# A change to a kernel

A Trainium2 kernel in raw Bass. Each change is traced through the code before it is run; then its result is given, and at the end why.

## The inputs

From the reference program:

~~~python
kernel_name = 'mk_seq_preln_d2_jaxref_r8_551a5b'
~~~

The reference program's inputs, by name, type and shape:

~~~text
L0_attn_x: float32 [4, 512, 128]
L0_attn_norm_m_w: float32 [128]
L0_attn_in_proj_w: float32 [512, 128]
L0_attn_conv_w: float32 [256, 1, 4]
L0_attn_conv_b: float32 [256]
L0_attn_x_proj_w: float32 [33, 256]
L0_attn_dt_w: float32 [256, 1]
L0_attn_dt_b: float32 [256]
L0_attn_A_log: float32 [256, 16]
L0_attn_D_skip: float32 [256]
L0_attn_out_proj_w: float32 [128, 256]
L0_attn_norm_attn_w: float32 [128]
L0_attn_q_w: float32 [128, 128]
L0_attn_k_w: float32 [64, 128]
L0_attn_v_w: float32 [64, 128]
L0_attn_o_w: float32 [128, 128]
L0_attn_norm_ffn_w: float32 [128]
L0_attn_gate_w: float32 [341, 128]
L0_attn_up_w: float32 [341, 128]
L0_attn_down_w: float32 [128, 341]
L0_ffn_W_fc: float32 [512, 128]
L0_ffn_ln_w: float32 [512]
L0_ffn_ln_b: float32 [512]
L0_ffn_W_proj: float32 [128, 512]
L1_attn_W_in: float32 [128, 512]
L1_attn_conv_w: float32 [4, 1, 256]
L1_attn_conv_b: float32 [256]
L1_attn_W_x: float32 [256, 96]
L1_attn_W_dt: float32 [64, 256]
L1_attn_b_dt: float32 [256]
L1_attn_A_log: float32 [256, 16]
L1_attn_D: float32 [256]
L1_attn_W_out: float32 [256, 128]
L1_ffn_router_w: float32 [128, 8]
L1_ffn_router_b: float32 [8]
L1_ffn_w1: float32 [8, 128, 1024]
L1_ffn_w2: float32 [8, 512, 128]
~~~

## The kernel

This version passes the check below. Parts that the changes do not touch are left out, as marked.

~~~python
from contextlib import ExitStack
import concourse.bass as bass
from concourse import mybir
P = 128
F32 = mybir.dt.float32
BF16 = mybir.dt.bfloat16
ALU = mybir.AluOpType
ACT = mybir.ActivationFunctionType
AX = mybir.AxisListType
LN_EPS = 1e-5
RMS_EPS = 1e-6
QUANT_EPS = 1e-6
N_HEADS = 4
EXP_LN = "natural_log_exp_and_others"
HBUF = 3
CBUF = 3
YLAG = 3
PER = {}
SETUP_DONE = []
def build(nc, d, sorted_rows, out):
    SEQS, D, T = d["xT"].shape
    TAPS = d["m0_cw"].shape[2]
    STATE = d["m0_Alog"].shape[2]
    HALVES = d["m0_Alog"].shape[0]
    FFN_H = d["gateT"].shape[1]
    FB = (FFN_H + P - 1) // P
    FFN_ROWS = [min(P, FFN_H - P * j) for j in range(FB)]
    MH = d["fcT"].shape[1] // P
    E = d["w1"].shape[0]
    MOE_H = d["w2"].shape[1]
    MB = MOE_H // P
    QB = T // P
    HD = D // N_HEADS
    SCALE = float(HD) ** -0.5
    BCR = 2 * STATE
    G = SEQS * QB
    NT = d["blank"].shape[0] // P
    ROW = d["blank"].shape[1]
    MEAN, RSTD, PROB, TOKEN = D, D + 1, D + 2, D + 3
    DTR = {0: 1, 1: d["m1_dtT"].shape[0]}
    assert D == P and T == 512 and HALVES == 2
    with ExitStack() as ctx:
        def sb(name, shape, dt=F32):
            return ctx.enter_context(nc.sbuf_tensor(name, shape, dt))
        bank = ctx.enter_context(nc.psum_tensor("bank", [P, 8, T], F32))
        sems = {}
        def new_sem(name, per=1, uses=("",)):
            handle = ctx.enter_context(nc.semaphore(name))
            for i, use in enumerate(uses):
                sems[use + name] = handle
                PER[use + name] = per * len(uses)
                BEFORE[use + name] = per * i
        ident = sb("ident", [P, P])
# ... lines 54 to 69 left out
        M = []
# ... lines 71 to 92 left out
        projb = sb("projb", [P, 1])
        router = sb("router", [P, E])
        router_b = sb("router_b", [P, E])
        w1 = sb("w1", [P, E, 2 * MOE_H])
        w2 = sb("w2", [P, E, MB, D])
        xin = sb("xin", [P, T])
        xl = sb("xl", [P, T])
        xn = [sb(f"xn{m}", [P, T]) for m in range(2)]
        rstd_m = sb("rstd_m", [P, T])
        xs_sets = [sb(f"xs{i}", [P, HALVES, T]) for i in range(2)]
        zs_sets = [sb(f"zs{i}", [P, HALVES, T]) for i in range(2)]
        dt_rows = sb("dt_rows", [DTR[1], T])
        parts = sb("parts", [3 * BCR, T], BF16)
        mid = sb("mid", [BCR, T], BF16)
        delta = sb("delta", [P, HALVES, T])
        du = sb("du", [P, HALVES, T])
        yd = du
        dbu = sb("dbu", [P, 2, HALVES, T])
        hst = sb("hst", [P, HBUF, HALVES, T])
        sp_abs, sp_max = hst[:, 0], hst[:, 1]
        hc = sb("hc", [P, 4, HALVES, T])
        csb = sb("csb", [P, CBUF, T])
        rest = csb[0:BCR, 0, :]
        xkeep = sb("xkeep", [P, T])
        h0 = sb("h0", [P, T])
        nrm = sb("nrm", [P, T])
        rstd_d = sb("rstd_d", [P, T])
        qs = sb("qs", [P, T])
        ks = sb("ks", [P, T])
        vs = sb("vs", [P, QB, D])
        nmax = sb("nmax", [P, N_HEADS * QB])
        psums = sb("psums", [P, QB, N_HEADS])
        rsums = sb("rsums", [P, QB, N_HEADS])
        attT = qs
        h1 = sb("h1", [P, T])
        gs = sb("gs", [P, 4, T])
        gc = sb("gc", [P, 4, T])
        prob, probT = gs, gc
        x1 = sb("x1", [P, T])
        att = x1[:].rearrange("p (j n) -> p j n", j=QB)
        x2 = sb("x2", [P, T])
        x3 = sb("x3", [P, SEQS, T])
        router_c = sb("router_c", [P, E])
        carved = [0]
        def in_gc(*dims):
            size = 1
            for n in dims:
                size *= n
            at = carved[0]
            carved[0] += size
            flat_tile = gc[:].rearrange("p j t -> p (j t)")[:, at:at + size]
            return flat_tile.rearrange("p (a b) -> p a b", b=dims[1]) if len(dims) == 2 else flat_tile
# ... lines 145 to 164 left out
        target = sb("target", [P, 2], mybir.dt.uint32)
        trows = hc[:].rearrange("p a h t -> p (a h t)")[:, 0:G * ROW].rearrange("p (g w) -> p g w", w=ROW)
        srows = hc[:].rearrange("p a h t -> p (a h t)")[:, 0:NT * ROW].rearrange("p (g w) -> p g w", w=ROW)
        nrow = gs[:, 0, 0:2 * D].rearrange("p (s n) -> p s n", s=2)
        xT = gs[:, 1, 0:2 * P].rearrange("p (s n) -> p s n", s=2)
        orow = gs[:, 2, 0:2 * D].rearrange("p (s n) -> p s n", s=2)
        es, ey, eyT = delta, du, xs_sets[0]
        absr = sb("absr", [P, 2])
        thr = sb("thr", [P, 4])
        qtmp, qtmp2 = gs[:, 0], gs[:, 1]
        MBANK, DBANK = 0, 6
        TILES = N_HEADS * QB
        for name, per in (
                ("first_loaded", 0), ("early_loaded", 0), ("late_loaded", 0), ("w_loaded", 0), ("setup_dve", 0), ("setup_act", 0), ("setup_pe", 0),
                ("x_loaded", 16), ("even_stored", 16), ("odd_stored", 16), ("xkeep", 1),
                ("ln_centered", 1), ("ln_squared", 1), ("ln_var", 1), ("ln_logged", 1), ("ln_rstd", 1), ("ln_done", 1),
                ("rms_squared", 1), ("rms_var", 1), ("rms_logged", 1), ("rms_rstd", 1), ("rms_done", 1),
                ("dn_squared", 1), ("dn_var", 1), ("dn_logged", 1), ("dn_rstd", 1), ("dn_done", 1), ("dn_centered", 1),
                ("raw", 2), ("tap", TAPS * HALVES), ("z", 2), ("xs", 2), ("zs", 2), ("proj", 1), ("dtrows", 1),
                ("hi", 1), ("rest", 1), ("mid", 1), ("midcopy", 1), ("lo", 1), ("dtp", 2),
                ("spabs", 2), ("spmax", 2), ("spexp", 1), ("spln", 1), ("delta", 1), ("du", 1),
                ("bbc", STATE), ("cbc", STATE), ("dA", 2 * STATE), ("ccopy", STATE),
                ("dbu", STATE), ("scan", 2 * STATE), ("hc", STATE), ("yacc", STATE),
                ("yd", 2), ("yg", 2), ("out", 1), ("res", 1),
                ("q_mm", 1), ("k_mm", 1), ("v_mm", 1), ("q_copy", 1), ("k_copy", 1), ("v_copy", 1),
                ("score", TILES), ("smax", TILES), ("prob", TILES), ("probT_mm", TILES),
                ("probT", TILES), ("pv", TILES), ("pv_copy", TILES), ("recip", 1), ("att", 1), ("attT_mm", 1),
                ("attT", 1), ("o_mm", 1), ("h1", 1),
                ("gate_mm", FB), ("up_mm", FB), ("gs", FB), ("gu", FB), ("down_mm", 1),
                ("ffn_res", 1), ("x1", 1),
                ("fc_mm", MH), ("gelu", MH), ("gmean", 1), ("gcen", MH), ("gsq", MH), ("pj_mm", 1), ("pj_scaled", 1),
                ("x2", 1),
("router_mm", 1), ("router_c", 1), ("xrow_mm", SEQS), ("xrow", SEQS), ("logit_mm", 1), ("stats", G),
                ("meanvar", G), ("mlog", 1), ("rstd", 1), ("lscaled", 1), ("lbiased", 1), ("lmax", 1), ("lsub", 1),
                ("lexp", 1), ("lsum", 1), ("eqm", 1), ("cand", 1), ("first", 1), ("onehot", 1), ("count_mm", 1),
                ("route", 0), ("rows_made", 0), ("row_of", 1), ("experts", 1), ("scattered", 16), ("blanked", 16),
                ("srows_first", 16), ("srows_rest", 16),
                ("nrow", 1), ("xT_mm", 1), ("xT", 1), ("ea_mm", 1), ("eg_mm", 1), ("es", 1), ("ey", 1),
                ("eyT_mm", 1), ("eyT", 1), ("down_e", 1), ("target", 1), ("orow", 1)):
            PER[name] = per
            sems[name] = ctx.enter_context(nc.semaphore(name))
        def nth(i, name, k=1):
            return i * PER[name] + k
        STORED = ("even_stored", "odd_stored")
        FIRST_TILES = 4
        HEAD = 6
        SIDE_STEPS = HEAD + STATE
        TILE0 = 3
        def set_of(c, m):
            return c % 2 if isinstance(c, int) else 1 - m
        def xl_of(c):
            return x2 if isinstance(c, int) and c == 1 else xl
        def seq(t, k):
            return t[:, k, :] if isinstance(k, int) else t[:, bass.ds(k, 1), :].rearrange("p o t -> p (o t)")
        first = [(dst[:], d[key]) for dst, key in ((center, "center"), (mean_d, "mean_d"), (norm_m, "norm_m"))]
        def weights_of(m):
            return [(M[m]["win"][:], d[f"m{m}_win"]), (M[m]["cw"][:], d[f"m{m}_cw"]),
                    (M[m]["cb"][:], d[f"m{m}_cb"]),
                    (M[m]["A"][:], d[f"m{m}_Alog"].rearrange("h p n -> p h n")),
                    (M[m]["wx"][:], d[f"m{m}_wx"].rearrange("(h p) n -> p h n", p=P)),
                    (M[m]["wdt"][:], d[f"m{m}_dtT"]),
                    (M[m]["db"][:], d[f"m{m}_db"]),
                    (M[m]["dskip"][:], d[f"m{m}_D"]),
                    (M[m]["wo"][:], d[f"m{m}_wo"].rearrange("(h p) n -> p h n", p=P))]
# ... lines 229 to 236 left out
        for j, rows in enumerate(FFN_ROWS):
# ... lines 238 to 245 left out
            def load_x(k):
                sp.dma_start(xin[:], d["xT"][bass.ds(k, 1), :, :].rearrange("o p t -> (o p) t")) \
                    .then_inc(sems["x_loaded"], 16)
# ... lines 249 to 268 left out
        def _(pool):
            def ff_side(k, step):
                if step == 7:
                    pool.wait_ge(sems["ffn_res"], nth(k, "ffn_res"))
                    pool.tensor_tensor(x1[:], nrm[:], xkeep[:], ALU.add).then_inc(sems["x1"], 1)
            def mamba(c, side):
                for step in range(HEAD):
                    side(step)
                for n in range(STATE):
                    side(HEAD + n)
                    pool.wait_ge(sems["scan"], nth(c, "scan", 2 * n + 2))
                    pool.wait_ge(sems["ccopy"], nth(c, "ccopy", n + 1))
                    if n >= 4:
                        pool.wait_ge(sems["yacc"], nth(c, "yacc", n - 3))
                    pool.tensor_tensor(hc[:, n % 4], hst[:, n % HBUF],
                                       csb[:, n % CBUF:n % CBUF + 1, :].to_broadcast([P, HALVES, T]),
                                       ALU.mult).then_inc(sems["hc"], 1)
            mamba(0, lambda step: None)
            mamba(1, lambda step: None)
# ... lines 288 to 307 left out
        def _(act):
            def exp_A_log(m):
                act.activation(M[m]["A"][:], M[m]["A"][:], ACT.Exp).then_inc(sems["setup_act"], 1)
            act.preload_act_table_set(EXP_LN)
            act.wait_ge(sems["setup_dve"], 1)
            def inverse_root(norm, i, var_bank, eps, tile):
                act.wait_ge(sems[norm + "_var"], nth(i, norm + "_var"))
                act.activation(tile[:], bank[:, var_bank, :], ACT.Ln, bias=eps[:]).then_inc(sems[norm + "_logged"], 1)
                act.wait_ge(sems[norm + "_logged"], nth(i, norm + "_logged"))
                act.activation(tile[:], tile[:], ACT.Exp, scale=-0.5).then_inc(sems[norm + "_rstd"], 1)
            def head_square(c, centered=0):
                act.wait_ge(sems["ln_centered"], nth(c, "ln_centered"))
                act.activation(rstd_m[:], bank[:, centered, :], ACT.Square).then_inc(sems["ln_squared"], 1)
            def head_norm(c, m, k):
                inverse_root("ln", c, 1, eps_ln, rstd_m)
                if m == 0:
                    act.wait_ge(sems["ln_done"], nth(c, "ln_done"))
                    act.activation(rstd_m[:], xl_of(c)[:], ACT.Square).then_inc(sems["rms_squared"], 1)
                    inverse_root("rms", k, 1, eps_rms, rstd_m)
            def head_silu(c, m):
                xs, zs = xs_sets[set_of(c, m)], zs_sets[set_of(c, m)]
                for h in range(HALVES):
                    act.wait_ge(sems["tap"], nth(c, "tap", HALVES * (TAPS - 1) + h + 1))
                    act.activation(xs[:, h], dbu[:, 0, h], ACT.Silu, bias=M[m]["cb"][:, h:h + 1]) \
                        .then_inc(sems["xs"], 1)
                for h in range(HALVES):
                    act.wait_ge(sems["z"], nth(c, "z", h + 1))
                    act.activation(zs[:, h], bank[:, DBANK + h, :], ACT.Silu).then_inc(sems["zs"], 1)
                act.preload_act_table_set(EXP_LN)
            def mamba(c, m, side, follower=None):
                def norm_ahead(step):
                    if follower and follower[1] == 0:
                        if step == 3:
                            head_square(follower[0], 4)
                        if step == 4:
                            inverse_root("ln", follower[0], 5, eps_ln, rstd_m)
                        if step == 5:
                            act.wait_ge(sems["ln_done"], nth(follower[0], "ln_done"))
                            act.activation(rstd_m[:], xl_of(follower[0])[:], ACT.Square) \
                                .then_inc(sems["rms_squared"], 1)
                        if step == 7:
                            inverse_root("rms", follower[2], 5, eps_rms, rstd_m)
                w = M[m]
                bc0 = 0 if m == 0 else DTR[1]
                dt0 = BCR if m == 0 else 0
                act.wait_ge(sems["proj"], nth(c, "proj"))
                act.activation(dt_rows[0:DTR[m], :], bank[dt0:dt0 + DTR[m], 0, :], ACT.Copy) \
                    .then_inc(sems["dtrows"], 1)
                act.activation(parts[0:BCR, :], bank[bc0:bc0 + BCR, 0, :], ACT.Copy).then_inc(sems["hi"], 1)
                side(0)
                act.wait_ge(sems["mid"], nth(c, "mid"))
                act.activation(parts[BCR:2 * BCR, :], mid[:], ACT.Copy).then_inc(sems["midcopy"], 1)
                for h in range(HALVES):
                    act.wait_ge(sems["dtp"], nth(c, "dtp", h + 1))
                    act.activation(sp_abs[:, h], bank[:, 2 + h, :], ACT.Abs, bias=w["db"][:, h:h + 1]) \
                        .then_inc(sems["spabs"], 1)
                act.wait_ge(sems["spabs"], nth(c, "spabs", 2))
                act.activation(sp_abs[:], sp_abs[:], ACT.Exp, scale=-1.0).then_inc(sems["spexp"], 1)
                act.wait_ge(sems["spexp"], nth(c, "spexp"))
                act.activation(sp_abs[:], sp_abs[:], ACT.Ln, bias=one_col[:]).then_inc(sems["spln"], 1)
                side(1)
                for step in range(2, HEAD):
                    norm_ahead(step)
                    side(step)
                act.wait_ge(sems["delta"], nth(c, "delta"))
                act.wait_ge(sems["spmax"], nth(c, "spmax", 2))
                for n in range(STATE):
                    act.wait_ge(sems["cbc"], nth(c, "cbc", n + 1))
                    if n >= CBUF:
                        act.wait_ge(sems["hc"], nth(c, "hc", n - CBUF + 1))
                    act.activation(csb[:, n % CBUF], bank[:, 1, :], ACT.Copy).then_inc(sems["ccopy"], 1)
                    for h in range(HALVES):
                        if n >= 1:
                            act.wait_ge(sems["scan"], nth(c, "scan", 2 * n - 1 + h))
                        act.activation(bank[:, 2 + h, :], delta[:, h], ACT.Exp,
                                       scale=w["A"][:, h, n:n + 1]).then_inc(sems["dA"], 1)
                    if follower and follower[1] == 1 and n == STATE - 1:
                        head_square(follower[0])
                    side(HEAD + n)
                    norm_ahead(HEAD + n)
                if follower:
                    if follower[1] == 1:
                        head_norm(*follower)
                    head_silu(follower[0], follower[1])
            def keep_x():
                act.activation(xkeep[:], xin[:], ACT.Copy).then_inc(sems["xkeep"], 1)
            def attention_side(k, step):
                if step == 0:
                    act.wait_ge(sems["res"], nth(side_res(k), "res"))
                    act.activation(rstd_d[:], h0[:], ACT.Square).then_inc(sems["dn_squared"], 1)
                    if not (isinstance(k, int) and k == 0):
                        keep_x()
                    inverse_root("dn", 4 * k, DBANK + 1, eps_rms, rstd_d)
                if step == 1:
                    act.wait_ge(sems["q_mm"], nth(k, "q_mm"))
                    act.activation(qs[:], bank[:, DBANK, :], ACT.Copy, scale=SCALE).then_inc(sems["q_copy"], 1)
                if step == 2:
                    act.wait_ge(sems["v_mm"], nth(k, "v_mm"))
                    act.activation(vs[:], bank[:, DBANK, :].rearrange("p (j n) -> p j n", j=QB), ACT.Copy) \
                        .then_inc(sems["v_copy"], 1)
                i = step - TILE0 - 2
                if 0 <= i < TILES:
                    keys = P * (i % QB + 1)
                    act.wait_ge(sems["probT_mm"], nth(k, "probT_mm", i + 1))
                    if i >= 2:
                        act.wait_ge(sems["pv"], nth(k, "pv", i - 1))
                    act.activation(probT[:, i % 2, 0:keys], bank[:, DBANK + i % 2, 0:keys], ACT.Copy) \
                        .then_inc(sems["probT"], 1)
                i = step - TILE0 - 1
                if 0 <= i < TILES:
                    h, j = i // QB, i % QB
                    keys = P * (j + 1)
                    act.wait_ge(sems["smax"], nth(k, "smax", i + 1))
                    if i >= 2:
                        act.wait_ge(sems["probT_mm"], nth(k, "probT_mm", i - 1))
                    act.activation(prob[:, i % 2, 0:keys], bank[:, DBANK + i % 2, 0:keys], ACT.Exp,
                                   bias=nmax[:, i:i + 1], accum_out=psums[:, j, h:h + 1]) \
                        .then_inc(sems["prob"], 1)
                i = step - TILE0 - 2
                if 0 <= i < TILES:
                    h, j = i // QB, i % QB
                    act.wait_ge(sems["pv"], nth(k, "pv", i + 1))
                    act.activation(att[:, j, HD * h:HD * h + HD], bank[:, DBANK + i % 2, 0:HD], ACT.Copy) \
                        .then_inc(sems["pv_copy"], 1)
                if step == SIDE_STEPS - 1:
                    act.wait_ge(sems["attT_mm"], nth(k, "attT_mm"))
                    act.activation(attT[:], bank[:, DBANK, :], ACT.Copy).then_inc(sems["attT"], 1)
            def ff_side(k, step):
                if step == 0:
# ... lines 437 to 461 left out
            def side_res(k):
                return 0 if isinstance(k, int) and k == 0 else 2 * k - 1
            def beside_attention(k, follower):
                mamba(2 * k, 1, lambda step: attention_side(k, step), follower)
            def beside_ff(k):
                mamba(2 * k + 1, 0, lambda step: ff_side(k, step), (2 * k + 2, 1, k))
# ... lines 468 to 493 left out
            act.wait_ge(sems["router_mm"], 1)
            act.activation(router_c[:], bank[:, 4, 0:E], ACT.Copy).then_inc(sems["router_c"], 1)
            act.wait_ge(sems["res"], nth(2 * SEQS - 1, "res"))
            for b in range(SEQS):
                act.wait_ge(sems["xrow_mm"], nth(0, "xrow_mm", b + 1))
                act.activation(trows[:, QB * b:QB * b + QB, 0:D], bank[:, b, :].rearrange("p (j n) -> p j n", n=D),
                               ACT.Copy).then_inc(sems["xrow"], 1)
            act.wait_ge(sems["meanvar"], nth(0, "meanvar", G))
            act.activation(trows[:, :, RSTD], meanvar[:, :, 1], ACT.Ln, bias=eps_ln[:]).then_inc(sems["mlog"], 1)
            act.wait_ge(sems["mlog"], 1)
            act.activation(trows[:, :, RSTD], trows[:, :, RSTD], ACT.Exp, scale=-0.5).then_inc(sems["rstd"], 1)
            act.wait_ge(sems["lsub"], 1)
            act.activation(le[:], lg[:], ACT.Exp).then_inc(sems["lexp"], 1)
            def turned(i, s):
                act.wait_ge(sems["xT_mm"], nth(i, "xT_mm"))
                act.activation(xT[:, s], bank[:, 0, 0:P], ACT.Copy).then_inc(sems["xT"], 1)
            def silu_of(i, s, reused):
                act.wait_ge(sems["ea_mm"], nth(i, "ea_mm"))
                if reused:
                    act.wait_ge(sems["ey"], nth(i - 2, "ey"))
                act.activation(es[:, s], bank[:, 1 + s, :], ACT.Silu).then_inc(sems["es"], 1)
            def hidden_turned(i, s, reused):
                act.wait_ge(sems["eyT_mm"], nth(i, "eyT_mm"))
                if reused:
                    act.wait_ge(sems["down_e"], nth(i - 2, "down_e"))
                act.activation(eyT[:, s], bank[:, 5, :], ACT.Copy).then_inc(sems["eyT"], 1)
            turned(0, 0)
            for i in range(2):
# ... lines 522 to 537 left out
        def _(dve):
# ... lines 539 to 542 left out
            def convolve(c, m):
                for k in reversed(range(TAPS)):
                    back = TAPS - 1 - k
                    for h in range(HALVES):
                        weight = M[m]["cw"][:, h, k:k + 1]
                        if back == 0:
                            dve.wait_ge(sems["raw"], nth(c, "raw", h + 1))
                            dve.tensor_scalar(dbu[:, 0, h], bank[:, 2 + h, :], weight, None, ALU.mult) \
                                .then_inc(sems["tap"], 1)
                        else:
                            dve.wait_ge(sems["tap"], nth(c, "tap", HALVES * (back - 1) + h + 1))
                            dve.scalar_tensor_tensor(dbu[:, 0, h, back:], bank[:, 2 + h, 0:T - back], weight,
                                                     dbu[:, 0, h, back:], ALU.mult, ALU.add).then_inc(sems["tap"], 1)
            def minus_A(m):
                dve.wait_ge(sems["setup_act"], m + 1)
                dve.tensor_scalar(M[m]["A"][:], M[m]["A"][:], -1.0, None, ALU.mult)
# ... lines 559 to 561 left out
                def step_done(ins):
                    ins.then_inc(sems["setup_dve"], 1)
                    last[0] += 1
                    dve.wait_ge(sems["setup_dve"], last[0])
# ... lines 566 to 579 left out
            def head_ln(c, m, centered=0):
                dve.wait_ge(sems["ln_rstd"], nth(c, "ln_rstd"))
                dve.tensor_tensor(xl_of(c)[:] if m == 0 else xn[1][:], bank[:, centered, :], rstd_m[:], ALU.mult) \
                    .then_inc(sems["ln_done"], 1)
            def head_rms(c, m, k):
                if m == 0:
                    dve.wait_ge(sems["rms_rstd"], nth(k, "rms_rstd"))
                    dve.scalar_tensor_tensor(xn[0][:], xl_of(c)[:], norm_m[:], rstd_m[:], ALU.mult, ALU.mult) \
                        .then_inc(sems["rms_done"], 1)
            def mamba(c, m, k, side, follower=None):
                def norm_ahead(step):
                    if follower and follower[1] == 0:
                        if step == 4:
                            head_ln(follower[0], 0, 4)
# ... lines 594 to 610 left out
                dve.wait_ge(sems["spln"], nth(c, "spln"))
                dve.tensor_tensor(delta[:], sp_max, sp_abs, ALU.add).then_inc(sems["delta"], 1)
                dve.wait_ge(sems["delta"], nth(c, "delta"))
                dve.tensor_tensor(du[:], delta[:], xs[:], ALU.mult).then_inc(sems["du"], 1)
                dve.wait_ge(sems["du"], nth(c, "du"))
                def input_of(n):
                    dve.wait_ge(sems["bbc"], nth(c, "bbc", n + 1))
                    dve.tensor_tensor(dbu[:, n % 2], du[:], bank[:, 0:1, :].to_broadcast([P, HALVES, T]),
                                      ALU.mult).then_inc(sems["dbu"], 1)
                input_of(0)
                for step in range(2, HEAD):
                    norm_ahead(step)
                    side(step)
                for n in range(STATE):
                    norm_ahead(HEAD + n)
                    side(HEAD + n)
                    if n + 1 < STATE:
                        if n >= 1:
                            dve.wait_ge(sems["scan"], nth(c, "scan", 2 * n))
                        input_of(n + 1)
                    dve.wait_ge(sems["dbu"], nth(c, "dbu", n + 1))
                    if n >= HBUF:
                        dve.wait_ge(sems["hc"], nth(c, "hc", n - HBUF + 1))
                    for h in range(HALVES):
                        dve.wait_ge(sems["dA"], nth(c, "dA", 2 * n + h + 1))
                        dve.tensor_tensor_scan(hst[:, n % HBUF, h], bank[:, 2 + h, :], dbu[:, n % 2, h],
                                               0.0, ALU.mult, ALU.add).then_inc(sems["scan"], 1)
                    if n == 1 and follower and follower[1] == 0:
                        head_rms(*follower)
                if follower:
                    if follower[1] == 1:
                        head_ln(*follower[:2])
                    convolve(*follower[:2])
                dve.wait_ge(sems["yacc"], nth(c, "yacc", STATE))
                for h in range(HALVES):
                    dve.scalar_tensor_tensor(yd[:, h], xs[:, h], w["dskip"][:, h:h + 1], bank[:, 4 + h, :],
                                             ALU.mult, ALU.add).then_inc(sems["yd"], 1)
                for h in range(HALVES):
                    dve.wait_ge(sems["yd"], nth(c, "yd", h + 1))
                    dve.tensor_tensor(yd[:, h], yd[:, h], zs[:, h], ALU.mult).then_inc(sems["yg"], 1)
                dve.wait_ge(sems["out"], nth(c, "out"))
                dst, res = (h0[:], xl_of(c)[:]) if m == 0 else (seq(x3, k), x2[:])
                dve.tensor_tensor(dst, bank[:, 1, :], res, ALU.add).then_inc(sems["res"], 1)
            def attention_side(k, step):
                if step == 0:
                    dve.wait_ge(sems["dn_rstd"], nth(4 * k, "dn_rstd"))
                    dve.scalar_tensor_tensor(nrm[:], h0[:], norm_a[:], rstd_d[:], ALU.mult, ALU.mult) \
                        .then_inc(sems["dn_done"], 1)
                if step == 1:
                    dve.wait_ge(sems["k_mm"], nth(k, "k_mm"))
                    dve.tensor_copy(ks[:], bank[:, DBANK + 1, :]).then_inc(sems["k_copy"], 1)
                i = step - TILE0 - 1
                if 0 <= i < TILES:
                    keys = P * (i % QB + 1)
                    dve.wait_ge(sems["score"], nth(k, "score", i + 1))
                    dve.tensor_reduce(nmax[:, i:i + 1], bank[:, DBANK + i % 2, 0:keys], AX.X, ALU.max,
                                      negate=True).then_inc(sems["smax"], 1)
                if step == SIDE_STEPS - 1:
                    dve.wait_ge(sems["prob"], nth(k, "prob", TILES))
                    dve.reciprocal(rsums[:], psums[:]).then_inc(sems["recip"], 1)
                    dve.wait_ge(sems["recip"], nth(k, "recip"))
                    dve.wait_ge(sems["pv_copy"], nth(k, "pv_copy", TILES))
                    heads = x1[:].rearrange("p (j n) -> p j n", n=HD)
                    dve.tensor_tensor(heads, heads, rsums[:].rearrange("p j h -> p (j h)").unsqueeze(2)
                                      .to_broadcast([P, QB * N_HEADS, HD]), ALU.mult).then_inc(sems["att"], 1)
                    dve.wait_ge(sems["o_mm"], nth(k, "o_mm"))
                    dve.tensor_tensor(h1[:], bank[:, DBANK + 1, :], h0[:], ALU.add).then_inc(sems["h1"], 1)
            def ff_side(k, step):
                if step == 0:
                    dve.wait_ge(sems["dn_rstd"], nth(4 * k + 1, "dn_rstd"))
                    dve.scalar_tensor_tensor(nrm[:], h1[:], norm_f[:], rstd_d[:], ALU.mult, ALU.mult) \
                        .then_inc(sems["dn_done"], 1)
                if step == 6:
                    for j, rows in enumerate(FFN_ROWS):
                        dve.wait_ge(sems["gs"], nth(k, "gs", j + 1))
                        dve.wait_ge(sems["up_mm"], nth(k, "up_mm", j + 1))
                        dve.tensor_tensor(gc[0:rows, j], gs[0:rows, j], bank[0:rows, DBANK + (j + 1) % 2, :],
                                          ALU.mult).then_inc(sems["gu"], 1)
                if step == 7:
                    dve.wait_ge(sems["down_mm"], nth(k, "down_mm"))
                    dve.tensor_tensor(nrm[:], bank[:, DBANK, :], h1[:], ALU.add).then_inc(sems["ffn_res"], 1)
                if step == 10:
                    dve.wait_ge(sems["dn_rstd"], nth(4 * k + 2, "dn_rstd"))
                    dve.tensor_tensor(nrm[:], bank[:, DBANK, :], rstd_d[:], ALU.mult).then_inc(sems["dn_done"], 1)
                if step in (15, 16):
                    dve.wait_ge(sems["gmean"], nth(k, "gmean"))
# ... lines 697 to 699 left out
                if step == 20:
                    dve.wait_ge(sems["pj_mm"], nth(k, "pj_mm"))
                    dve.wait_ge(sems["dn_rstd"], nth(4 * k + 3, "dn_rstd"))
                    dve.tensor_tensor(h1[:], bank[:, DBANK, :], rstd_d[:], ALU.mult).then_inc(sems["pj_scaled"], 1)
                if step == 21:
                    dve.wait_ge(sems["pj_scaled"], nth(k, "pj_scaled"))
                    dve.scalar_tensor_tensor(x2[:], h1[:], projb[:], x1[:], ALU.add, ALU.add) \
                        .then_inc(sems["x2"], 1)
            def beside_attention(k, follower):
                mamba(2 * k, 1, k - 1, lambda step: attention_side(k, step), follower)
            def beside_ff(k):
                mamba(2 * k + 1, 0, k + 1, lambda step: ff_side(k, step), (2 * k + 2, 1, k))
# ... lines 712 to 736 left out
            for g in range(G):
                if g % QB == 0:
                    dve.wait_ge(sems["xrow"], nth(0, "xrow", g // QB + 1))
                dve.bn_stats(stats[:, g, :], trows[:, g, 0:D]).then_inc(sems["stats"], 1)
            for g in range(G):
# ... lines 742 to 760 left out
            dve.scalar_tensor_tensor(cand[:], lg[:], 0.0, eminus[:].unsqueeze(1).to_broadcast([P, G, E]),
                                     ALU.is_ge, ALU.mult).then_inc(sems["cand"], 1)
            dve.wait_ge(sems["cand"], 1)
            dve.tensor_reduce(first_of[:], cand[:], AX.X, ALU.min).then_inc(sems["first"], 1)
            dve.wait_ge(sems["first"], 1)
            dve.tensor_tensor(onehot[:], eminus[:].unsqueeze(2).to_broadcast([P, E, G]),
                              first_of[:].unsqueeze(1).to_broadcast([P, E, G]), ALU.is_equal).then_inc(sems["onehot"], 1)
            dve.wait_ge(sems["lexp"], 1)
            dve.tensor_reduce(lsum[:], le[:], AX.X, ALU.add).then_inc(sems["lsum"], 1)
            dve.wait_ge(sems["lsum"], 1)
            dve.reciprocal(trows[:, :, PROB], lsum[:]).then_inc(sems["rows_made"], 1)
            step = [0]
            def routed(ins):
                ins.then_inc(sems["route"], 1)
                step[0] += 1
                dve.wait_ge(sems["route"], step[0])
# ... lines 777 to 784 left out
            dve.wait_ge(sems["rows_made"], 4)
            dve.tensor_tensor(place[:], place[:], ranks, ALU.add).then_inc(sems["rows_made"], 1)
            routed(dve.tensor_reduce(tiles_of[:], starts[:], AX.X, ALU.add))
            routed(dve.tensor_tensor_scan(tiles_upto[:], ones[:, 0:E], tiles_of[:], 0.0, ALU.mult, ALU.add))
# ... lines 789 to 801 left out
            def normalized(i, s, reused, index):
                if reused:
                    dve.wait_ge(sems["xT_mm"], nth(i - 2, "xT_mm"))
                dve.tensor_scalar(nrow[:, s], index(0, D), index(MEAN, MEAN + 1), index(RSTD, RSTD + 1),
                                  ALU.subtract, ALU.mult).then_inc(sems["nrow"], 1)
            def gated(i, s, reused):
                dve.wait_ge(sems["es"], nth(i, "es"))
                dve.wait_ge(sems["eg_mm"], nth(i, "eg_mm"))
                if reused:
                    dve.wait_ge(sems["eyT_mm"], nth(i - 2, "eyT_mm"))
                dve.tensor_tensor(ey[:, s], es[:, s], bank[:, 3 + s, :], ALU.mult).then_inc(sems["ey"], 1)
            def finished(i, s, pair, index):
                if not (isinstance(pair, int) and pair == 0):
                    dve.wait_ge(sems[STORED[s]], nth(pair - 1, STORED[s], 16))
                dve.tensor_scalar(target[:, s:s + 1], index(TOKEN, TOKEN + 1), 0.0, None, ALU.add) \
                    .then_inc(sems["target"], 1)
                dve.wait_ge(sems["down_e"], nth(i, "down_e"))
                dve.scalar_tensor_tensor(orow[:, s], bank[:, 6 + s, 0:D], index(PROB, PROB + 1), index(0, D),
                                         ALU.mult, ALU.add).then_inc(sems["orow"], 1)
            def of_tile(i):
                if isinstance(i, int):
                    return lambda a, b: srows[:, i, a:b]
                return lambda a, b: srows[:, bass.ds(i, 1), a:b].rearrange("p o w -> p (o w)")
# ... lines 825 to 845 left out
        def _(pe):
            def mm(dst, lhsT, rhs, start=True, stop=True):
                return pe.matmul(dst, lhsT, rhs, start=start, stop=stop)
            def sum_magnitudes():
                pe.wait_ge(sems["setup_dve"], 3)
                pe.wait_ge(sems["zs"], nth(1, "zs", HALVES))
                mm(bank[:, DBANK, 0:2], ones[:], absr[:]).then_inc(sems["setup_pe"], 1)
            def project_bias():
                pe.wait_ge(sems["setup_dve"], SETUP_DONE[0])
                for j in range(MH):
                    last = mm(bank[:, DBANK, 2:3], proj[:, j, :], lnb[:, j:j + 1], j == 0, j == MH - 1)
                last.then_inc(sems["setup_pe"], 1)
                pe.wait_ge(sems["setup_dve"], SETUP_DONE[0] + 1)
            def variance(norm, i, dst_bank, tile):
                pe.wait_ge(sems[norm + "_squared"], nth(i, norm + "_squared"))
                mm(bank[:, dst_bank, :], mean_d[:], tile[:]).then_inc(sems[norm + "_var"], 1)
            def head_center(c, m, k, centered=0):
                if m == 0:
                    pe.wait_ge(sems["x_loaded"], nth(k, "x_loaded", 16))
                else:
                    pe.wait_ge(sems["x2"], nth(k, "x2"))
                mm(bank[:, centered, :], center[:], (xin if m == 0 else x2)[:]).then_inc(sems["ln_centered"], 1)
            def head_input(c, m, k, halves=tuple(range(HALVES))):
                if m == 0:
                    pe.wait_ge(sems["rms_done"], nth(k, "rms_done"))
                else:
                    pe.wait_ge(sems["ln_done"], nth(c, "ln_done"))
                for h in halves:
                    mm(bank[:, 2 + h, :], M[m]["win"][:, P * h:P * h + P], xn[m][:]).then_inc(sems["raw"], 1)
            def head_gate(c, m, k):
                if m == 0 and not (isinstance(c, int) and c <= 1):
                    pe.wait_ge(sems["h1"], nth(k - 1, "h1"))
                for h in range(HALVES):
                    mm(bank[:, DBANK + h, :], M[m]["win"][:, P * (HALVES + h):P * (HALVES + h + 1)], xn[m][:]) \
                        .then_inc(sems["z"], 1)
            def mamba(c, m, k, side, late_side, behind, follower=None):
                def norm_ahead(step):
                    if follower and follower[1] == 0:
                        if step == 3:
                            head_center(*follower, 4)
                        if step == 4:
                            variance("ln", follower[0], 5, rstd_m)
                        if step == 7:
                            variance("rms", follower[2], 5, rstd_m)
                w = M[m]
                xs = xs_sets[set_of(c, m)]
                rows = DTR[m] + BCR
                for h in range(HALVES):
                    pe.wait_ge(sems["xs"], nth(c, "xs", h + 1))
                    last = mm(bank[0:rows, 0, :], w["wx"][:, h, :], xs[:, h], h == 0, h == HALVES - 1)
                last.then_inc(sems["proj"], 1)
                side(0)
                late_side(0)
                pe.wait_ge(sems["dtrows"], nth(c, "dtrows"))
                for h in range(HALVES):
                    mm(bank[:, 2 + h, :], w["wdt"][:, P * h:P * h + P], dt_rows[0:DTR[m], :]) \
                        .then_inc(sems["dtp"], 1)
                side(1)
                late_side(1)
                pe.wait_ge(sems["hi"], nth(c, "hi"))
                pe.wait_ge(sems["midcopy"], nth(c, "midcopy"))
                pe.wait_ge(sems["lo"], nth(c, "lo"))
                def spread(n):
                    if n >= 1:
                        pe.wait_ge(sems["dbu"], nth(c, "dbu", n))
                    mm(bank[:, 0, :], pick[:, n, :], parts[:]).then_inc(sems["bbc"], 1)
                    if n >= 1:
                        pe.wait_ge(sems["ccopy"], nth(c, "ccopy", n))
                    mm(bank[:, 1, :], pick[:, STATE + n, :], parts[:]).then_inc(sems["cbc"], 1)
                def accumulate(n):
                    pe.wait_ge(sems["hc"], nth(c, "hc", n + 1))
                    if n == 0 and follower and follower[1] == 0:
                        pe.wait_ge(sems["rms_done"], nth(follower[2], "rms_done"))
                    for h in range(HALVES):
                        last = mm(bank[:, 4 + h, :], ident[:], hc[:, n % 4, h], n == 0, n == STATE - 1)
                    last.then_inc(sems["yacc"], 1)
                spread(0)
                for step in range(2, HEAD):
                    norm_ahead(step)
                    side(step)
                    late_side(step)
                spread(1)
                for n in range(STATE):
                    norm_ahead(HEAD + n)
                    if follower and follower[1] == 1 and n == STATE - 1:
                        pe.wait_ge(sems["dbu"], nth(c, "dbu", STATE))
                        head_center(*follower)
                    side(HEAD + n)
                    late_side(HEAD + n)
                    if n + 2 < STATE:
                        spread(n + 2)
                    if n >= YLAG:
                        accumulate(n - YLAG)
                    behind(HEAD + n)
                pe.wait_ge(sems["ccopy"], nth(c, "ccopy", STATE))
                if follower and follower[1] == 1:
                    variance("ln", follower[0], 1, rstd_m)
                for i in range(YLAG):
                    if i < YLAG - 1 or not follower:
                        accumulate(STATE - YLAG + i)
                    if follower and follower[1] == 0 and i < HALVES:
                        pe.wait_ge(sems["scan"], nth(c, "scan", 2 * STATE - 1 + i))
                        head_input(*follower, (i,))
                    if follower and follower[1] == 1 and i == 0:
                        pe.wait_ge(sems["scan"], nth(c, "scan", 2 * STATE))
                        head_input(*follower)
                if follower:
                    accumulate(STATE - 1)
                    head_gate(*follower)
                for h in range(HALVES):
                    pe.wait_ge(sems["yg"], nth(c, "yg", h + 1))
                    last = mm(bank[:, 1, :], w["wo"][:, h, :], yd[:, h], h == 0, h == HALVES - 1)
                last.then_inc(sems["out"], 1)
            def attention_side(k, step):
                if step == 0:
                    variance("dn", 3 * k, DBANK + 1, rstd_d)
                if step == 1:
                    pe.wait_ge(sems["dn_done"], nth(3 * k, "dn_done"))
                    mm(bank[:, DBANK, :], wq[:], nrm[:]).then_inc(sems["q_mm"], 1)
                    mm(bank[:, DBANK + 1, :], wk[:], nrm[:]).then_inc(sems["k_mm"], 1)
                if step == 2:
                    pe.wait_ge(sems["q_copy"], nth(k, "q_copy"))
                    for j in range(QB):
                        last = mm(bank[:, DBANK, P * j:P * j + P], nrm[:, P * j:P * j + P], wv[:])
                    last.then_inc(sems["v_mm"], 1)
                    pe.wait_ge(sems["k_copy"], nth(k, "k_copy"))
                i = step - TILE0 - 2
                if 0 <= i < TILES:
                    h, j = i // QB, i % QB
                    pe.wait_ge(sems["probT"], nth(k, "probT", i + 1))
                    for t in range(j + 1):
                        last = mm(bank[:, DBANK + i % 2, 0:HD], probT[:, i % 2, P * t:P * t + P],
                                  vs[:, t, HD * h:HD * h + HD], t == 0, t == j)
                    last.then_inc(sems["pv"], 1)
            def attention_late(k, step):
                i = step - TILE0 - 1
                if 0 <= i < TILES:
                    pe.wait_ge(sems["prob"], nth(k, "prob", i + 1))
                    for t in range(i % QB + 1):
                        last = pe.transpose(bank[:, DBANK + i % 2, P * t:P * t + P], prob[:, i % 2, P * t:P * t + P],
                                            ident[:])
                    last.then_inc(sems["probT_mm"], 1)
                i = step - TILE0
# ... lines 989 to 1060 left out
            def nothing(step):
                pass
            def beside_attention(k, follower):
                mamba(2 * k, 1, k - 1, lambda step: attention_side(k, step), lambda step: attention_late(k, step),
                      nothing, follower)
            def beside_ff(k):
                mamba(2 * k + 1, 0, k + 1, lambda step: ff_side(k, step), nothing, lambda step: ff_behind(k, step),
                      (2 * k + 2, 1, k))
            pe.wait_ge(sems["first_loaded"], 16 * len(first))
            head_center(0, 0, 0)
            variance("ln", 0, 1, rstd_m)
# ... lines 1072 to 1091 left out
            for step in range(SIDE_STEPS):
                ff_side(SEQS - 1, step)
                ff_behind(SEQS - 1, step)
            pe.wait_ge(sems["res"], nth(2 * SEQS - 2, "res"))
            head_center(2 * SEQS - 1, 1, SEQS - 1)
            variance("ln", 2 * SEQS - 1, 1, rstd_m)
            head_input(2 * SEQS - 1, 1, SEQS - 1)
            head_gate(2 * SEQS - 1, 1, SEQS - 1)
            mamba(2 * SEQS - 1, 1, SEQS - 1, nothing, nothing, nothing)
            pe.wait_ge(sems["res"], nth(2 * SEQS - 1, "res"))
            mm(bank[:, 4, 0:E], center[:], router[:]).then_inc(sems["router_mm"], 1)
            for b in range(SEQS):
# ... lines 1104 to 1113 left out
            def turn(i, s):
                pe.wait_ge(sems["nrow"], nth(i, "nrow"))
                pe.transpose(bank[:, 0, 0:P], nrow[:, s], ident[:]).then_inc(sems["xT_mm"], 1)
            def expert(i):
                return nc.values_load(expert_of[0:1, i:i + 1] if isinstance(i, int) else expert_of[0:1, bass.ds(i, 1)],
                                      engines=[mybir.EngineType.PE], min_val=0, max_val=E - 1,
                                      skip_runtime_bounds_check_because="clamped to the last expert on the chip")
            def up(i, s, reused):
                e = expert(i)
                of_expert = w1[:, bass.ds(e, 1), :].rearrange("p o n -> p (o n)")
                pe.wait_ge(sems["xT"], nth(i, "xT"))
                if reused:
                    pe.wait_ge(sems["es"], nth(i - 2, "es"))
                mm(bank[:, 1 + s, :], xT[:, s], of_expert[:, 0:MOE_H]).then_inc(sems["ea_mm"], 1)
                if reused:
                    pe.wait_ge(sems["ey"], nth(i - 2, "ey"))
                mm(bank[:, 3 + s, :], xT[:, s], of_expert[:, MOE_H:]).then_inc(sems["eg_mm"], 1)
            def turn_hidden(i, s):
                pe.wait_ge(sems["ey"], nth(i, "ey"))
                if not (isinstance(i, int) and i == 0):
                    pe.wait_ge(sems["eyT"], nth(i - 1, "eyT"))
                for j in range(MB):
                    last = pe.transpose(bank[:, 5, P * j:P * j + P], ey[:, s, P * j:P * j + P], ident[:])
                last.then_inc(sems["eyT_mm"], 1)
            def down(i, s, reused):
                e = expert(i)
                of_expert = w2[:, bass.ds(e, 1), :, :].rearrange("p o j n -> p (o j) n")
                pe.wait_ge(sems["eyT"], nth(i, "eyT"))
                if reused:
                    pe.wait_ge(sems["orow"], nth(i - 2, "orow"))
                for j in range(MB):
                    last = mm(bank[:, 6 + s, 0:D], eyT[:, s, P * j:P * j + P], of_expert[:, j, :], j == 0, j == MB - 1)
                last.then_inc(sems["down_e"], 1)
# ... lines 1147 to 1171 left out
def kernel(**a):
# ... lines 1173 to 1178 left out
    SEQS, T, D = x.shape
# ... lines 1180 to 1182 left out
    STATE, E, QB, BCR = 16, 8, T // 128, 32
# ... lines 1184 to 1189 left out
    TOKENS = SEQS * T
    G = TOKENS // 128
    NT = G + E + (G + E) % 2
# ... lines 1193 to 1195 left out
    def per_head(w):
        return w.reshape(2, 32, D)[heads].reshape(128, D).T
# ... lines 1198 to 1231 left out
    for name, v in put.items():
        v = np.ascontiguousarray(v)
        arrays["in_" + name] = v
        dram[name] = nc.dram_tensor("in_" + name, v.shape, mybir.dt.from_np(v.dtype), kind="ExternalInput").ap()
    out = nc.dram_tensor("out_rows", (TOKENS + NT * 128, D), mybir.dt.float32, kind="ExternalOutput").ap()
    sorted_rows = nc.dram_tensor("sorted_rows", (NT * 128, D + 4), mybir.dt.float32).ap()
# ... lines 1238 to 1241 left out
~~~

## The check

Each version is built for the chip and then run in the instruction-level simulator with its race detector on. The run must end, and the outputs must be finite and agree with the reference within bounds. A version can fail by a data race, a semaphore race, a deadlock, NaN or inf, wrong values, a read of memory that it has not written, or a refusal by the build. The simulator fills memory that was never written with NaN and refuses most reads of bytes that still belong to an earlier tile. The race detector takes semaphore waits and drains, with what follows from them, as order. Queue order serves between TensorE's matmuls and transposes, except in the row-tile case below; on another engine it does not order a compute instruction's write after an earlier compute instruction's read, whatever the distance. It also counts as data races, when nothing orders them, two engines on one PSUM bank and 32-partition quadrant, reads included; two matmuls from different row tiles of one tiling mode into one bank and quadrant; and two Pool instructions in which different Q7 cores both read or both write the same 16 partitions, the cores being counted from each operand's start partition. A wait on an engine's compute instruction covers its earlier compute instructions. Most reads of SBUF or PSUM bytes last written under another tensor's name are refused, padding included.

## Change 1, to the kernel above

~~~diff
--- before.py
+++ after.py
@@ -108,6 +108,7 @@
         du = sb("du", [P, HALVES, T])
         yd = du
         dbu = sb("dbu", [P, 2, HALVES, T])
+        ygt = dbu[:, 1]
         hst = sb("hst", [P, HBUF, HALVES, T])
         sp_abs, sp_max = hst[:, 0], hst[:, 1]
         hc = sb("hc", [P, 4, HALVES, T])
@@ -184,8 +185,8 @@
                 ("hi", 1), ("rest", 1), ("mid", 1), ("midcopy", 1), ("lo", 1), ("dtp", 2),
                 ("spabs", 2), ("spmax", 2), ("spexp", 1), ("spln", 1), ("delta", 1), ("du", 1),
                 ("bbc", STATE), ("cbc", STATE), ("dA", 2 * STATE), ("ccopy", STATE),
-                ("dbu", STATE), ("scan", 2 * STATE), ("hc", STATE), ("yacc", STATE),
-                ("yd", 2), ("yg", 2), ("out", 1), ("res", 1),
+                ("dbu", STATE), ("scan", 2 * STATE), ("hc", STATE), ("yacc", STATE + 1),
+                ("skip", 2), ("yg", 2), ("ygT_mm", 2), ("ygT", 2), ("out", 1), ("res", 1),
                 ("q_mm", 1), ("k_mm", 1), ("v_mm", 1), ("q_copy", 1), ("k_copy", 1), ("v_copy", 1),
                 ("score", TILES), ("smax", TILES), ("prob", TILES), ("probT_mm", TILES),
                 ("probT", TILES), ("pv", TILES), ("pv_copy", TILES), ("recip", 1), ("att", 1), ("attT_mm", 1),
@@ -366,6 +367,10 @@
                 act.wait_ge(sems["spexp"], nth(c, "spexp"))
                 act.activation(sp_abs[:], sp_abs[:], ACT.Ln, bias=one_col[:]).then_inc(sems["spln"], 1)
                 side(1)
+                act.wait_ge(sems["du"], nth(c, "du"))
+                for h in range(HALVES):
+                    act.activation(xs_sets[set_of(c, m)][:, h], xs_sets[set_of(c, m)][:, h], ACT.Copy,
+                                   scale=w["dskip"][:, h:h + 1]).then_inc(sems["skip"], 1)
                 for step in range(2, HEAD):
                     norm_ahead(step)
                     side(step)
@@ -389,6 +394,8 @@
                     if follower[1] == 1:
                         head_norm(*follower)
                     head_silu(follower[0], follower[1])
+                act.wait_ge(sems["ygT_mm"], nth(c, "ygT_mm", 1))
+                act.activation(yd[:, 0], bank[:, 4, :], ACT.Copy).then_inc(sems["ygT"], 1)
             def keep_x():
                 act.activation(xkeep[:], xin[:], ACT.Copy).then_inc(sems["xkeep"], 1)
             def attention_side(k, step):
@@ -641,13 +648,11 @@
                     if follower[1] == 1:
                         head_ln(*follower[:2])
                     convolve(*follower[:2])
-                dve.wait_ge(sems["yacc"], nth(c, "yacc", STATE))
-                for h in range(HALVES):
-                    dve.scalar_tensor_tensor(yd[:, h], xs[:, h], w["dskip"][:, h:h + 1], bank[:, 4 + h, :],
-                                             ALU.mult, ALU.add).then_inc(sems["yd"], 1)
-                for h in range(HALVES):
-                    dve.wait_ge(sems["yd"], nth(c, "yd", h + 1))
-                    dve.tensor_tensor(yd[:, h], yd[:, h], zs[:, h], ALU.mult).then_inc(sems["yg"], 1)
+                dve.wait_ge(sems["yacc"], nth(c, "yacc", STATE + 1))
+                for i in range(HALVES):
+                    dve.tensor_tensor(ygt[:, i], bank[:, 4 + i, :], zs[:, i], ALU.mult).then_inc(sems["yg"], 1)
+                dve.wait_ge(sems["ygT_mm"], nth(c, "ygT_mm", 2))
+                dve.tensor_copy(yd[:, 1], bank[:, 5, :]).then_inc(sems["ygT"], 1)
                 dve.wait_ge(sems["out"], nth(c, "out"))
                 dst, res = (h0[:], xl_of(c)[:]) if m == 0 else (seq(x3, k), x2[:])
                 dve.tensor_tensor(dst, bank[:, 1, :], res, ALU.add).then_inc(sems["res"], 1)
@@ -875,9 +880,11 @@
             def head_gate(c, m, k):
                 if m == 0 and not (isinstance(c, int) and c <= 1):
                     pe.wait_ge(sems["h1"], nth(k - 1, "h1"))
-                for h in range(HALVES):
-                    mm(bank[:, DBANK + h, :], M[m]["win"][:, P * (HALVES + h):P * (HALVES + h + 1)], xn[m][:]) \
-                        .then_inc(sems["z"], 1)
+                for j in range(QB):
+                    last = mm(bank[:, DBANK + j // 2, 2 * P * (j % 2):2 * P * (j % 2) + 2 * P],
+                              xn[m][:, P * j:P * j + P], M[m]["win"][:, HALVES * P:2 * HALVES * P])
+                    if j % 2:
+                        last.then_inc(sems["z"], 1)
             def mamba(c, m, k, side, late_side, behind, follower=None):
                 def norm_ahead(step):
                     if follower and follower[1] == 0:
@@ -916,9 +923,18 @@
                     pe.wait_ge(sems["hc"], nth(c, "hc", n + 1))
                     if n == 0 and follower and follower[1] == 0:
                         pe.wait_ge(sems["rms_done"], nth(follower[2], "rms_done"))
-                    for h in range(HALVES):
-                        last = mm(bank[:, 4 + h, :], ident[:], hc[:, n % 4, h], n == 0, n == STATE - 1)
-                    last.then_inc(sems["yacc"], 1)
+                    turn_in(hc[:, n % 4], n == 0, False).then_inc(sems["yacc"], 1)
+                def turn_in(rows, first, final):
+                    for j in range(QB):
+                        for h in range(HALVES):
+                            at = 2 * P * (j % 2) + P * h
+                            last = pe.matmul(bank[:, 4 + j // 2, at:at + P], rows[:, h, P * j:P * j + P], ident[:],
+                                             start=first and at == 0, stop=final and at == 3 * P,
+                                             is_transpose=True, skip_group_check=True)
+                    return last
+                def add_skip():
+                    pe.wait_ge(sems["skip"], nth(c, "skip", HALVES))
+                    turn_in(xs, False, True).then_inc(sems["yacc"], 1)
                 spread(0)
                 for step in range(2, HEAD):
                     norm_ahead(step)
@@ -943,6 +959,8 @@
                 for i in range(YLAG):
                     if i < YLAG - 1 or not follower:
                         accumulate(STATE - YLAG + i)
+                        if i == YLAG - 1:
+                            add_skip()
                     if follower and follower[1] == 0 and i < HALVES:
                         pe.wait_ge(sems["scan"], nth(c, "scan", 2 * STATE - 1 + i))
                         head_input(*follower, (i,))
@@ -951,9 +969,16 @@
                         head_input(*follower)
                 if follower:
                     accumulate(STATE - 1)
+                    add_skip()
                     head_gate(*follower)
+                pe.wait_ge(sems["yg"], nth(c, "yg", HALVES))
                 for h in range(HALVES):
-                    pe.wait_ge(sems["yg"], nth(c, "yg", h + 1))
+                    for j in range(QB):
+                        at = 2 * P * (j % 2) + P * h
+                        last = pe.transpose(bank[:, 4 + h, P * j:P * j + P], ygt[:, j // 2, at:at + P], ident[:])
+                    last.then_inc(sems["ygT_mm"], 1)
+                for h in range(HALVES):
+                    pe.wait_ge(sems["ygT"], nth(c, "ygT", h + 1))
                     last = mm(bank[:, 1, :], w["wo"][:, h, :], yd[:, h], h == 0, h == HALVES - 1)
                 last.then_inc(sems["out"], 1)
             def attention_side(k, step):
~~~

### Trace

1. The hunks in order.
 - `ygt = dbu[:, 1]` is a new name for half of `dbu`, shape [P, 2, 512].
 - The semaphore table sets `yacc` to STATE + 1 = 17 per mamba, drops `yd`, and adds `skip`, `ygT_mm` and `ygT`, each 2.
 - ACT in `mamba` waits `du`, then scales `xs` by `dskip` in place and increments `skip`.
 - The end of ACT `mamba` waits for the first `ygT_mm`, then copies bank 4 to `yd[:, 0]` and increments `ygT`.
 - The end of DVE `mamba` forms `ygt` from banks 4 and 5 and `zs`, then copies bank 5 to `yd[:, 1]` and increments `ygT`.
 - `head_gate` writes banks 6 and 7 with tokens on partitions.
 - `accumulate` becomes accumulating transposes into banks 4 and 5; `add_skip` adds `xs` the same way.
 - The last hunks call `add_skip`, transpose `ygt` back into banks 4 and 5, and wait `ygT` before the `wo` matmuls.

2. `ygt` shares bytes with `dbu[:, 1]`, last read by the DVE scan at n = 15. Does the new DVE write run over that read? DVE waits `nth(c, "yacc", STATE + 1)`. PE reaches that count only after `accumulate(15)`, which waits `hc` 16. Pool increments `hc` after waiting `scan` 32, so the chain covers both scans. `convolve` touches only `dbu[:, 0]`. The next writer, `input_of(1)` of c + 1, follows DVE's wait on `ygT_mm` 2, which covers the PE transposes reading `ygt`. This closes.

3. `yacc` counts: sixteen calls of `accumulate` and one `add_skip` give 17. With a follower, i = 0 and 1 accumulate 13 and 14, then `accumulate(STATE - 1)` and `add_skip()` run. Without one, i = 2 accumulates 15 and calls `add_skip`. Pool's waits use `nth`, so they shift with PER = 17. The counts agree on both paths.

4. The skip scaling overwrites `xs`. PE's projection read is covered by ACT's earlier wait on `proj`; DVE's `du` read is covered by `nth(c, "du")`. Could waiting on `du` before ACT's step 2 deadlock? `delta` needs `spln`, which ACT issued just before. The DVE and PE sides printed for steps 0 and 1 need ACT sides 0 and 1, already issued; part of DVE `mamba` and of `ff_side` is left out. No printed line makes a cycle. The next Silu into the same `xs` set comes in mamba c + 1 or later, after `proj` of c + 1, which follows `add_skip` in PE order. The operand is a [P, 1] scale in SBUF, a form that the Trainium skill's ScalarE page gives for ACTIVATE. The load of `dskip` sits in the same `weights_of` list as `cb` and `db`; the wait itself is left out.

5. Gate layout: j = 0 writes bank 6 columns 0 to 255, j = 1 columns 256 to 511, and j = 2, 3 do the same in bank 7. `z` increments at j = 1 and j = 3, so two per mamba, each when its bank is full. `zs[:, i]` then holds, on token partitions, column 256 * (j % 2) + 128 * h + channel.

6. `turn_in` writes block (j, h) to bank 4 + j // 2 at `2 * P * (j % 2) + P * h`, the same layout as `zs`. For n = 0, `start` is set at j = 0, h = 0 and at j = 2, h = 0, one per bank; the other blocks of that bank find their bits clear and overwrite. For n = 1 all add. Do transposes add? The Trainium skill's PSUM page denies accumulation only to 1- and 2-byte transposes and says that an fp32 transpose sets the bit; `hc`, `xs` and `ident` are F32. For n = 0 the existing `rms_done` wait still precedes the first write, which protects the norm's use of banks 4 and 5. The values look right.

7. The return path: PE waits `nth(c, "yg", HALVES)`, so DVE has read both banks before they are rewritten. For h = 0, j = 0..3 reads `ygt[:, j // 2, at:at + P]` and writes bank 4 columns 128j; h = 1 fills bank 5. ACT reads bank 4 while PE may write bank 5, a different bank. DVE waits for `ygT_mm` 2 and reads bank 5 only. No PSUM conflict appears. `yd` is `du`; its last reader, `input_of(15)`, precedes `yg` on DVE, so both copies follow it.

8. `ygT` has two producers. ACT: `act.activation(yd[:, 0], bank[:, 4, :], ACT.Copy).then_inc(sems["ygT"], 1)` after `ygT_mm` 2c + 1. DVE: `dve.tensor_copy(yd[:, 1], bank[:, 5, :]).then_inc(sems["ygT"], 1)` after `ygT_mm` 2c + 2. PE waits `nth(c, "ygT", h + 1)`. For c = 0 those values are 1 before reading `yd[:, 0]` and 2 before `yd[:, 1]`. Is ACT's increment forced to be the first? DVE's copy waits only for PE's second group of transposes, and PE issues that group without waiting for ACT. ACT may still be in `head_silu` or the table preload when DVE finishes. So the value 1 can come from either engine, and if it is DVE's, PE reads `yd[:, 0]` while ACT has not written it.

9. Could another wait save step 8? Between the transposes and the `wo` matmul for h = 0, PE has only the `ygT` wait. The wait for the value 2 is total and sound, but it sits after the first matmul. The fault occurs in every mamba, from c = 0 on.

10. Are waits across mambas sound? Before `out` of c, PE has seen 2c + 2, and the next increments require `ygT_mm` of c + 1, so counts do not mix between mambas. Only the intermediate value is ambiguous.

11. Ranking: the `ygT` wait at 2c + 1 can be met by increments of two unordered engines, whatever order a run takes. The stale read of `yd[:, 0]` is its consequence and occurs only if DVE gets there first. Layout, counts and bank use close. The forecast is a semaphore race on `ygT` at the first mamba's output projection, with a data race on `yd[:, 0]` as the neighbouring label.

Verdict before the run: it fails with a semaphore race (chance of passing: 4 in 100).

### Result

The version failed with a semaphore race.

~~~text
SemaphoreRace: PE (I-4839) waits for semaphore $158 ygT >= 1, which can be met by Activation (I-1016) (incremented it to 1) and also by DVE (I-2833) (incremented it to 2): on hardware the wait may pass after either.
~~~

## Trying a fix

Step 8 found this fault: PE's wait for `ygT` >= 1 accepts Activation's increment (I-1016) or DVE's (I-2833). A repair can make PE wait for both; the full count, taken before the first `wo` matmul, does so without another semaphore.

~~~diff
--- before.py
+++ after.py
@@ -978,6 +978,6 @@
                         last = pe.transpose(bank[:, 4 + h, P * j:P * j + P], ygt[:, j // 2, at:at + P], ident[:])
                     last.then_inc(sems["ygT_mm"], 1)
+                pe.wait_ge(sems["ygT"], nth(c, "ygT", HALVES))
                 for h in range(HALVES):
-                    pe.wait_ge(sems["ygT"], nth(c, "ygT", h + 1))
                     last = mm(bank[:, 1, :], w["wo"][:, h, :], yd[:, h], h == 0, h == HALVES - 1)
                 last.then_inc(sems["out"], 1)
~~~

The count 2c + 2 needs both copies of mamba c, and neither engine can increment `ygT` again until PE has passed this wait and issued the next transposes, so no other increment can meet it. No cycle arises, since neither copy waits for `out` of the same mamba. The remaining risk is a fault that the race hid, above all in the accumulating transposes or in left-out lines. Chance of passing: 85 in 100.

The patched version passed the check.

The run confirms that waiting for both `ygT` increments before the first `wo` matmul removes the race; the patched version was not run on a chip. The patch cures the fault, with more order than needed: the h = 0 matmul reads only `yd[:, 0]`, yet now also waits for DVE's copy to `yd[:, 1]`. That gives up the possible overlap of the two. The two engines still share the copies. No other printed line shows the same slip.

## Why change 1 failed

The check's rule decides: an increment that a wait did not count, and that is large enough to stand in for one that it counted, is safe only when it is ordered after that wait or after the increments it counted. The two copies' increments had neither order. Before the change DVE alone wrote both halves of `yd` and incremented `yg` for them, in its own order, so the count h + 1 named the half.

A chip could be harmed. The engines run independently and synchronize only through semaphores, as the Trainium skill's architecture page says. If DVE finishes first, the `wo` matmul for h = 0 can read `yd[:, 0]` before ACT has written it; then the bytes still hold `du`. How often that would happen was not measured.

The trace in hindsight. The forecast was right about the semaphore race; the data race that it named as a neighbouring label was not the one reported. Steps 8 and 9 decided it, and both hold: the producers are unordered, and no other wait stands between the transposes and the h = 0 matmul. Step 10 also holds, and the patched version rests on it: counts do not mix between mambas, so the full count is unambiguous.

Step 4 partly rested on left-out lines of `mamba` and `ff_side`. The patched version keeps the layout, counts and in-place scaling of steps 2 to 7 and passes.

To carry over. When a change lets two producers increment one semaphore, check each wait for an intermediate count: unless every increment that the wait does not count, and that is large enough to stand in for one that it counts, is ordered after that wait or after the increments that it counts, wait for the full count or give each producer its own semaphore.
